# A change to a kernel

A Trainium2 kernel in Tile for eight cores. Each change is traced through the code before it is run; then its result is given, and at the end why.

## The inputs

From the reference program:

~~~python
kernel_name = 'mk_seq_preln_d1_jaxref_r4_c3c013'
~~~

The reference program's inputs, by name, type and shape, before any split over the cores:

~~~text
L0_attn_x: bfloat16 [4, 2048, 512]
L0_attn_time_maa_k: bfloat16 [1, 1, 512]
L0_attn_time_maa_v: bfloat16 [1, 1, 512]
L0_attn_time_maa_r: bfloat16 [1, 1, 512]
L0_attn_time_maa_g: bfloat16 [1, 1, 512]
L0_attn_time_decay: bfloat16 [32, 1]
L0_attn_time_faaaa: bfloat16 [32, 1]
L0_attn_Wr: bfloat16 [512, 512]
L0_attn_Wk: bfloat16 [512, 512]
L0_attn_Wv: bfloat16 [512, 512]
L0_attn_Wg: bfloat16 [512, 512]
L0_attn_Wo: bfloat16 [512, 512]
L0_attn_gamma: bfloat16 [512]
L0_attn_beta: bfloat16 [512]
L0_ffn_W0: bfloat16 [2048, 512]
L0_ffn_bias0: bfloat16 [2048]
L0_ffn_W1: bfloat16 [512, 2048]
L0_ffn_bias1: bfloat16 [512]
~~~

## The kernel

This version passes the check below.

~~~python
from concourse import mybir, bass
BF = mybir.dt.bfloat16
F32 = mybir.dt.float32
I32 = mybir.dt.int32
ALU = mybir.AluOpType
ACT = mybir.ActivationFunctionType
AX = mybir.AxisListType
P = 128
C = 512
NB = 4
NT = 8
H = 32
NF = 16
EPS_LN = 1e-5
EPS_GN = 1e-5 * 144
def input_shard_spec():
    return {}
def kernel(tc, ins, outs):
    nc = tc.nc
    ins = {k: v[tuple(slice(None) for _ in v.shape)] for k, v in ins.items()}
    outs = [o[tuple(slice(None) for _ in o.shape)] for o in outs]
    out = outs[0]
    V, S, G, PE = nc.vector, nc.scalar, nc.gpsimd, nc.tensor
    from contextlib import ExitStack
    with ExitStack() as es:
        sb = es.enter_context(tc.sbuf_pool(name="sb", bufs=1))
        wk = es.enter_context(tc.sbuf_pool(name="wk", bufs=2))
        ps = es.enter_context(tc.psum_pool(name="ps", bufs=1))
        dr = es.enter_context(tc.tile_pool(name="dr", bufs=1, space=bass.MemoryType.DRAM))
        es.enter_context(tc.manual_schedule(engines={mybir.EngineType.Pool}))
        es_early = ExitStack()
        ea = es_early.enter_context(tc.sbuf_pool(name="ea", bufs=1))
        tpb = ps.tile([P, 512], F32, name="tpb")
        half = [0]
        def pmm(name, tag="mm", dt=F32):
            if tag == "tp":
                half[0] ^= 1
                t = tpb[:, 256 * half[0]:256 * half[0] + 256]
                return t if dt == F32 else t.bitcast(dt)
            n = 512 * (1 if dt == F32 else 2)
            return ps.tile([P, n], dt, name=name, tag=tag, bufs={"mm": 3, "sc": 2, "y": 2}[tag])
        def x4(name):
            return ea.tile([P, NB, 512], BF, name=name, tag="x4", bufs=4)
        pid_s = nc.sync.partition_id()
        xf = ins["L0_attn_x"].flatten_outer_dims()
        x = sb.tile([P, NT, C], BF, name="x")
        xh = ea.tile([1, C], BF, name="xh")
        for a, z in ((0, 2), (2, 4), (4, 6), (6, 8)):
            src = xf[bass.ds(pid_s * 1024 + a * P, (z - a) * P), :].rearrange("(t p) c -> p t c", p=P)
            nc.sync.dma_start(x[:, a:z, :], src)
            if a == 0:
                nc.sync.dma_start(xh[:], xf[bass.ds((pid_s * 1024 + 8191) % 8192, 1), :])
        def wT_load(pool, name, nb_out, nb_in):
            t = pool.tile([P, nb_in, nb_out * P], BF, name="wT_" + name)
            nc.sync.dma_start_transpose(t[:], ins[name])
            return t
        td = ins["L0_attn_time_decay"].flatten()
        tdm = ea.tile([8, NB], BF, name="tdm")
        nc.gpsimd.dma_start(tdm[:], td.rearrange("(b h) -> h b", h=8))
        tdu = ea.tile([P, 2, H], BF, name="tdu")
        nc.gpsimd.dma_start(tdu[:, 0, :], td.partition_broadcast(P))
        nc.gpsimd.dma_start(tdu[:, 1, :], ins["L0_attn_time_faaaa"].flatten().partition_broadcast(P))
        vr = ea.tile([16, P], BF, name="vr")
        vr2 = ea.tile([24, P], BF, name="vr2")
        for i, n in enumerate(["time_maa_k", "time_maa_v", "time_maa_r", "time_maa_g"]):
            nc.scalar.dma_start(vr[4 * i:4 * i + 4, :], ins["L0_attn_" + n].flatten().rearrange("(b p) -> b p", p=P))
        wv_nat = x4("wv_nat")
        nc.scalar.dma_start(wv_nat[:], ins["L0_attn_Wv"].rearrange("(o p) c -> p o c", p=P))
        wkT = wT_load(ea, "L0_attn_Wk", 4, 4)
        wrT = wT_load(ea, "L0_attn_Wr", 4, 4)
        wgT = wT_load(ea, "L0_attn_Wg", 4, 4)
        woT = wT_load(sb, "L0_attn_Wo", 4, 4)
        w0T = wT_load(sb, "L0_ffn_W0", NF, 4)
        w1T = wT_load(sb, "L0_ffn_W1", 4, NF)
        first = ExitStack()
        first.enter_context(tc.manual_schedule(engines={mybir.EngineType.PE, mybir.EngineType.Activation, mybir.EngineType.DVE}))
        warm = sb.tile([P, 256], BF, name="warm")
        V.memset(warm[:], 0.5)
        ident = sb.tile([P, P], BF, name="ident")
        V.memset(ident[:], 1.0)
        blk = sb.tile([P, 8, 16], BF, name="blk")
        V.memset(blk[:], 1.0)
        sel = ea.tile([8, P], BF, name="sel")
        V.memset(sel[:], 1.0)
        It = ea.tile([P, 64], BF, name="It")
        V.memset(It[:], 1.0)
        alt = ea.tile([P, 4, 2], F32, name="alt")
        V.memset(alt[:, :, 0:1], 0.0)
        V.memset(alt[:, :, 1:2], 1.0)
        G.affine_select(out=ident[:], in_=ident[:], pattern=[[1, P]], compare_op=ALU.is_equal, fill=0.0, base=0, channel_multiplier=-1)
        G.affine_select(out=blk[:], in_=blk[:], pattern=[[-16, 8], [0, 16]], compare_op=ALU.is_ge, fill=0.0, base=0, channel_multiplier=1)
        G.affine_select(out=blk[:], in_=blk[:], pattern=[[16, 8], [0, 16]], compare_op=ALU.is_ge, fill=0.0, base=15, channel_multiplier=-1)
        G.affine_select(out=sel[:], in_=sel[:], pattern=[[1, P]], compare_op=ALU.is_ge, fill=0.0, base=0, channel_multiplier=-16)
        G.affine_select(out=sel[:], in_=sel[:], pattern=[[-1, P]], compare_op=ALU.is_ge, fill=0.0, base=15, channel_multiplier=16)
        pid_v = nc.vector.partition_id()
        hm = sb.tile([P, 1], F32, name="hm")
        V.tensor_copy(hm[:], alt[:].rearrange("p a b -> p (a b)")[:, bass.ds(pid_v, 1)])
        hmb = ea.tile([1, 1], BF, name="hmb")
        V.tensor_copy(hmb[:], hm[0:1, :])
        cen = ea.tile([P, P], BF, name="cen")
        V.scalar_tensor_tensor(cen[:], blk[:].rearrange("p a b -> p (a b)"), -1.0 / 16, ident[:], ALU.mult, ALU.add)
        par = sb.tile([P, 2], F32, name="par")
        V.tensor_reduce(par[:], blk[:, :, 0:1].rearrange("p (g two) o -> p two (g o)", two=2), AX.X, ALU.add)
        e63 = ea.tile([P, 1], F32, name="e63")
        c64 = ea.tile([P, 17], F32, name="c64")
        ci = ea.tile([P, 64], F32, name="ci")
        Et = ea.tile([P, 64], F32, name="Et")
        for q in range(2):
            r = slice(64 * q, 64 * q + 64)
            G.iota(e63[r, :], [[0, 1]], base=63, channel_multiplier=-1, allow_small_or_imprecise_dtypes=True)
            G.iota(Et[r, :], [[1, 64]], base=-1, channel_multiplier=-1, allow_small_or_imprecise_dtypes=True)
            G.affine_select(out=It[r, :], in_=It[r, :], pattern=[[1, 64]], compare_op=ALU.is_equal, fill=0.0, base=0, channel_multiplier=-1)
        for q in range(2):
            r = slice(64 * q, 64 * q + 64)
            G.affine_select(out=Et[r, :], in_=Et[r, :], pattern=[[1, 64]], compare_op=ALU.is_gt, fill=1e34, base=0, channel_multiplier=-1)
        G.iota(c64[:], [[64, 17]], base=0, channel_multiplier=0, allow_small_or_imprecise_dtypes=True)
        G.iota(ci[:], [[1, 64]], base=0, channel_multiplier=0, allow_small_or_imprecise_dtypes=True)
        v = sb.tile([P, NT, C], BF, name="v")
        nc.gpsimd.dma_start(vr2[0:4, :], ins["L0_attn_gamma"].rearrange("(b p) -> b p", p=P))
        nc.gpsimd.dma_start(vr2[4:8, :], ins["L0_attn_beta"].rearrange("(b p) -> b p", p=P))
        nc.gpsimd.dma_start(vr2[8:24, :], ins["L0_ffn_bias0"].rearrange("(b p) -> b p", p=P))
        b1bc = sb.tile([P, C], BF, name="b1bc")
        nc.gpsimd.dma_start(b1bc[:], ins["L0_ffn_bias1"].partition_broadcast(P))
        def rsqrt_steps(o, var, n, scale, eps, tag):
            v = wk.tile([P, n], F32, name="rs_v" + tag, bufs=2)
            b = wk.tile([P, n], F32, name="rs_b" + tag, bufs=2)
            y = wk.tile([P, n], F32, name="rs_y" + tag, bufs=2)
            y2 = wk.tile([P, n], F32, name="rs_z" + tag, bufs=2)
            yield V.tensor_scalar(v[:], var, 0.5 * scale, 0.5 * eps, ALU.mult, ALU.add)
            yield V.tensor_scalar(y[:].bitcast(I32), v[:].bitcast(I32), -0.5, 1597463007.0 - 4194304.0, ALU.mult, ALU.add)
            for src, dst in ((y[:], y2[:]), (y2[:], o)):
                if n == 1:
                    yield V.tensor_scalar(b[:], src, src, v[:], ALU.mult, ALU.mult)
                    yield V.tensor_scalar(dst, b[:], 1.5, src, ALU.subtract, ALU.mult)
                else:
                    yield V.tensor_tensor(b[:], src, src, ALU.mult)
                    yield V.tensor_tensor(b[:], b[:], v[:], ALU.mult)
                    yield V.scalar_tensor_tensor(dst, b[:], 1.5, src, ALU.subtract, ALU.mult)
        def weave(steps, work):
            work = list(work)
            for _ in steps:
                if work:
                    work.pop(0)()
            for fn in work:
                fn()
        lwrow = ea.tile([P, H], F32, name="lwrow")
        lwP = ea.tile([P, NB], F32, name="lwP")
        kwt = ea.tile([P, H, 16], BF, name="kwt")
        w64 = sb.tile([P, 17, NB], F32, name="w64")
        rwt = sb.tile([P, NB, 64], BF, name="rwt")
        vec = sb.tile([P, 40], F32, name="vec")
        def w64_table():
            for b in range(NB):
                S.activation(w64[:, :, b], c64[:], ACT.Exp, scale=lwP[:, b:b + 1])
        def rw_table():
            for b in range(NB):
                S.activation(rwt[:, b, :], ci[:], ACT.Exp, scale=lwP[:, b:b + 1])
        def late_vectors():
            vt2 = pmm("vt2", "tp", BF)
            PE.transpose(vt2[:, 0:24], vr2[:], ident[0:24, 0:24])
            V.tensor_copy(vec[:, 16:40], vt2[:, 0:24])
        def maa(i, b):
            return vec[:, 4 * i + b:4 * i + b + 1]
        wvT = ea.tile([P, NB, C], BF, name="wvT")
        def wv_centre(b):
            t = pmm("wvp")
            for o in range(4):
                PE.matmul(t[:, o * P:(o + 1) * P], wv_nat[:, o, b * P:(b + 1) * P], cen[:], start=True, stop=True)
            S.copy(wvT[:, b, :], t[:])
        O = 8
        xT = ea.tile([P, NB, 1024 + O], BF, name="xT")
        dT = ea.tile([P, NB, 1024], BF, name="dT")
        mv = ea.tile([P, NT + 1, 2], F32, name="mv")
        rst = ea.tile([P, NT + 1], F32, name="rst")
        V.memset(mv[:, 0, :], 1.0)
        xnh = ea.tile([1, C], BF, name="xnh")
        kT = sb.tile([P, NB, 1024], BF, name="kT")
        Sall = ea.tile([P, 17, NB, 32], F32, name="Sall")
        V.memset(Sall[:, 0], 0.0)
        D = sb.tile([P, 4, 8, 64], BF, name="D")
        xkvs, kvs = {}, {}
        dparts = {}
        def decay_a(g):
            lwg = lwrow[:].rearrange("p (b g q) -> p g b q", b=4, g=4, q=2)[:, g]
            da = wk.tile([P, 4, 2, 64], F32, name="da", tag="f2k", bufs=2)
            Eb = Et[:].unsqueeze(1).unsqueeze(1).to_broadcast([P, 4, 2, 64])
            G.tensor_tensor(da[:], lwg.unsqueeze(3).to_broadcast([P, 4, 2, 64]), Eb, ALU.mult)
            dparts["a", g] = da
        def decay_b(g):
            S.activation(D[:, g], dparts["a", g][:].rearrange("p b q i -> p (b q) i"), ACT.Exp)
        def decay_u(g):
            ug = tdu[:, 1, :].rearrange("p (b g q) -> p g b q", b=4, g=4, q=2)[:, g]
            Ib = It[:].unsqueeze(1).unsqueeze(1).to_broadcast([P, 4, 2, 64])
            ud = ea.tile([P, 4, 2, 64], BF, name="ud", bufs=3)
            G.tensor_tensor(ud[:], ug.unsqueeze(3).to_broadcast([P, 4, 2, 64]), Ib, ALU.mult)
            dparts[g] = ud
        def decay_table(g):
            V.tensor_tensor(D[:, g], D[:, g], dparts[g][:].rearrange("p b q i -> p (b q) i"), ALU.add)
        sts = {}
        def stats_a(i):
            sts[i] = wk.tile([P, 6], F32, name="st", bufs=4)
            V.bn_stats(sts[i][:], x[:, i, :])
        def stats_b(i):
            V.bn_aggr(mv[:, 1 + i, :], sts[i][:])
        def stats(i):
            stats_a(i)
            stats_b(i)
        def halo_stats():
            xq = ea.tile([1, C], BF, name="xq")
            sums = ea.tile([1, 3], F32, name="sums")
            S.activation(xq[:], xh[:], ACT.Copy, accum_out=sums[:, 0:1])
            S.activation(sums[:, 1:2], sums[:, 0:1], ACT.Copy, scale=-1.0 / C)
            S.activation(xq[:], xh[:], ACT.Square, bias=sums[:, 1:2], accum_out=sums[:, 2:3])
            S.activation(mv[0:1, 0, 1:2], sums[:, 2:3], ACT.Copy, scale=1.0 / C)
            S.activation(mv[0:1, 0, 0:1], sums[:, 1:2], ACT.Copy, scale=-1.0)
        def inv_std(q0, q1):
            c0 = 2 * q0 + (1 if q0 else 0)
            c1 = 2 * q1 + 3
            return rsqrt_steps(rst[:, c0:c1], mv[:, c0:c1, 1], c1 - c0, 1.0, EPS_LN, "lhmn"[q0])
        tps = {}
        def ln_apply(i):
            xi = ea.tile([P, C], BF, name="xn", bufs=3)
            V.tensor_scalar(xi[:], x[:, i, :], mv[:, 1 + i, 0:1], rst[:, 1 + i:2 + i], ALU.subtract, ALU.mult)
            tps[i] = xi
        def ln_transpose(q):
            tps["t", q] = tp = pmm("xtp", "mm", BF)
            for j, i in enumerate((2 * q, 2 * q + 1)):
                for b in range(NB):
                    PE.transpose(tp[:, b * 256 + j * P:b * 256 + (j + 1) * P], tps[i][:, b * P:(b + 1) * P], ident[:])
        def ln_copy(q):
            S.copy(xT[:, :, O + q * 256:O + (q + 1) * 256], tps["t", q][:].rearrange("p (b t) -> p b t", b=NB))
        def shift_diff(q, E):
            lo, hi = q * 256, (q + 1) * 256
            E.tensor_tensor(dT[:, :, lo:hi], xT[:, :, O + lo - 1:O + hi - 1], xT[:, :, O + lo:O + hi], ALU.subtract)
        def mix_alloc(q):
            xkv = x4("xkv")
            xkvs[q] = xkv[:, :, 0:256], xkv[:, :, 256:512]
        later = []
        def run_later():
            while later:
                later.pop(0)()
        def k_mix(q):
            lo, hi = q * 256, (q + 1) * 256
            xk = xkvs[q][0]
            na = 2 if q == 0 else 4
            def add(a, z):
                V.tensor_tensor(xk[:, a:z], xk[:, a:z], xT[:, a:z, O + lo:O + hi], ALU.add)
            for b in range(na, NB):
                later.append(lambda b=b: S.activation(xk[:, b, :], dT[:, b, lo:hi], ACT.Copy, scale=maa(0, b)))
            mul = [lambda b=b: V.tensor_scalar(xk[:, b, :], dT[:, b, lo:hi], maa(0, b), None, ALU.mult) for b in range(na)]
            if q:
                return mul + [lambda: add(0, 4)]
            run_later()
            return mul + [lambda: add(0, 2), lambda: add(2, 4)]
        def v_mix(q):
            lo, hi = q * 256, (q + 1) * 256
            for b in range(NB):
                S.activation(xkvs[q][1][:, b, :], dT[:, b, lo:hi], ACT.Copy, scale=maa(1, b))
        def v_add(q):
            lo, hi = q * 256, (q + 1) * 256
            xv = xkvs[q][1]
            G.tensor_tensor(xv, xv, xT[:, :, O + lo:O + hi], ALU.add)
        def k_proj(q, m):
            lo, hi = q * 256, (q + 1) * 256
            t = pmm("kp")
            for mm in range(2):
                for b in range(NB):
                    PE.matmul(t[:, mm * 256:mm * 256 + 256], wkT[:, b, (m + mm) * P:(m + mm + 1) * P], xkvs[q][0][:, b, :], start=(b == 0), stop=(b == NB - 1))
            S.copy(kT[:, m:m + 2, lo:hi], t[:].rearrange("p (m t) -> p m t", m=2))
        def v_proj(q, j):
            i = 2 * q + j
            t = pmm("vp", "sc")
            for b in range(NB):
                PE.matmul(t[:], xkvs[q][1][:, b, j * P:(j + 1) * P], wvT[:, b, :], start=(b == 0), stop=(b == NB - 1))
            S.copy(v[:, i, :], t[:])
        def kw_transpose(i):
            kvs["t", i] = tk = pmm("tk", "tp", BF)
            for b in range(NB):
                PE.transpose(tk[:, b * P:(b + 1) * P], kT[:, b, i * P:(i + 1) * P], ident[:])
        def kw_scale(i):
            kw = wk.tile([P, C], BF, name="kw", bufs=3)
            V.tensor_tensor(kw[:], kvs["t", i][:, 0:C], kwt[:].rearrange("p h n -> p (h n)"), ALU.mult)
            kvs[i] = kw
        def kv_outer(q):
            kvs["kv", q] = kv = [pmm("kv", "y") for _ in range(2)]
            for j in range(2):
                i = 2 * q + j
                for p in range(16):
                    b, g = p // 4, p % 4
                    for h in range(2):
                        r = slice(64 * h, 64 * h + 64)
                        PE.matmul(kv[h][32 * g:32 * g + 32, j * 128 + b * 32:j * 128 + b * 32 + 32], kvs[i][r, 32 * p:32 * p + 32],
                                  v[r, i, 32 * p:32 * p + 32], start=True, stop=True, tile_position=(64 * h, 32 * g))
        def state_steps(q):
            for j in range(2):
                for h in range(2):
                    c = 4 * q + 2 * j + h
                    yield V.tensor_tensor(Sall[:, c + 1], Sall[:, c], w64[:, 1, :].unsqueeze(2).to_broadcast([P, NB, 32]), ALU.mult)
                    yield V.tensor_tensor(Sall[:, c + 1], Sall[:, c + 1], kvs["kv", q][h][:, j * 128:(j + 1) * 128].rearrange("p (b c) -> p b c", b=4), ALU.add)
        rT = sb.tile([P, NB, 1024], BF, name="rT")
        gT = sb.tile([P, NB, 1024], BF, name="gT")
        rg = {}
        def r_mix(hf):
            lo, hi = hf * 512, (hf + 1) * 512
            rg[0, hf] = xr = x4("xr")
            if hf == 0:
                mul = [lambda b=b: V.tensor_scalar(xr[:, b, :], dT[:, b, lo:hi], maa(2, b), None, ALU.mult) for b in range(NB)]
            else:
                mul = [lambda b=b: S.activation(xr[:, b, :], dT[:, b, lo:hi], ACT.Copy, scale=maa(2, b)) for b in range(NB)]
            cut = [(G if b < 2 else V, b, b + 1) for b in range(4)] if hf else ((G, 0, 3), (V, 3, 4))
            return mul + [lambda E=E, a=a, z=z: E.tensor_tensor(xr[:, a:z, :], xr[:, a:z, :], xT[:, a:z, O + lo:O + hi], ALU.add) for E, a, z in cut]
        def g_mix(hf):
            lo, hi = hf * 512, (hf + 1) * 512
            rg[1, hf] = xg = x4("xg")
            mul = [lambda b=b: S.activation(xg[:, b, :], dT[:, b, lo:hi], ACT.Copy, scale=maa(3, b)) for b in range(NB)]
            cut = [(G if b < 2 else V, b, b + 1) for b in range(4)] if hf else ((G, 0, 2), (V, 2, 4))
            return mul + [lambda E=E, a=a, z=z: E.tensor_tensor(xg[:, a:z, :], xg[:, a:z, :], xT[:, a:z, O + lo:O + hi], ALU.add) for E, a, z in cut]
        def run(fns):
            for fn in fns:
                fn()
        def rg_proj(k, hf, m):
            w = wgT if k else wrT
            rg["t", k, hf, m] = t = pmm("rgp")
            for b in range(NB):
                PE.matmul(t[:], w[:, b, m * P:(m + 1) * P], rg[k, hf][:, b, :], start=(b == 0), stop=(b == NB - 1))
        def rg_copy(k, hf, m):
            lo, hi = hf * 512, (hf + 1) * 512
            if k:
                S.activation(gT[:, m, lo:hi], rg["t", k, hf, m][:], ACT.Silu)
            else:
                S.copy(rT[:, m, lo:hi], rg["t", k, hf, m][:])
        wps = pmm("wps", "y")
        def warm_up(n):
            for _ in range(n):
                PE.matmul(wps[:, 0:256], warm[:, 0:P], warm[:], start=True, stop=True)
        warm_up(26)
        halo_stats()
        S.activation(lwrow[:], tdu[:, 0, :], ACT.Exp)
        lp = pmm("lp", "tp")
        PE.matmul(lp[:, 0:NB], sel[:], tdm[:], start=True, stop=True)
        S.activation(lwP[:], lp[:, 0:NB], ACT.Exp)
        stats(0)
        stats(1)
        weave(inv_std(0, 0), [lambda: V.tensor_scalar(lwrow[:], lwrow[:], 1e4, 1e-30, ALU.min, ALU.max),
                              lambda: V.tensor_scalar(lwrow[:], lwrow[:], -1.0, None, ALU.mult),
                              lambda: V.tensor_scalar(lwP[:], lwP[:], 1e4, -1.0, ALU.min, ALU.mult)])
        decay_a(0)
        decay_a(1)
        for b in range(3):
            wv_centre(b)
        S.activation(kwt[:], lwrow[:].unsqueeze(2).to_broadcast([P, H, 16]), ACT.Exp, scale=e63[:])
        ln_apply(0)
        ln_apply(1)
        V.tensor_scalar(xnh[:], xh[:], mv[0:1, 0, 0:1], rst[0:1, 0:1], ALU.subtract, ALU.mult)
        ln_transpose(0)
        hp = pmm("hp", "tp")
        for b in range(NB):
            PE.matmul(hp[:, b:b + 1], xnh[0:1, b * P:(b + 1) * P], hmb[0:1, 0:1], start=True, stop=True)
        ln_copy(0)
        wv_centre(3)
        vt = pmm("vt", "tp", BF)
        PE.transpose(vt[:, 0:16], vr[:], ident[0:16, 0:16])
        warm_up(22)
        stats_a(2)
        V.tensor_copy(xT[:, :, O - 1:O], hp[:, 0:NB].unsqueeze(2))
        stats_a(3)
        V.tensor_copy(vec[:, 0:16], vt[:, 0:16])
        mix_alloc(0)
        shift_diff(0, V)
        stats_b(2)
        stats_b(3)
        km = k_mix(0)
        weave(inv_std(1, 1), km)
        v_mix(0)
        v_add(0)
        decay_u(0)
        decay_u(1)
        ln_apply(2)
        ln_apply(3)
        k_proj(0, 0)
        ln_transpose(1)
        ln_copy(1)
        k_proj(0, 2)
        stats(4)
        stats(5)
        mix_alloc(1)
        weave(inv_std(2, 2), [lambda: shift_diff(1, V)] + k_mix(1))
        v_mix(1)
        v_add(1)
        decay_u(2)
        v_proj(0, 0)
        v_proj(0, 1)
        ln_apply(4)
        ln_apply(5)
        stats(6)
        stats(7)
        kw_transpose(0)
        kw_transpose(1)
        kw_scale(0)
        kw_scale(1)
        decay_b(0)
        k_proj(1, 0)
        ln_transpose(2)
        ln_copy(2)
        k_proj(1, 2)
        w64_table()
        mix_alloc(2)
        weave(inv_std(3, 3), [lambda: shift_diff(2, V)] + k_mix(2))
        v_mix(2)
        v_add(2)
        v_proj(1, 0)
        v_proj(1, 1)
        decay_b(1)
        decay_a(2)
        decay_a(3)
        kw_transpose(2)
        kw_transpose(3)
        kv_outer(0)
        weave(state_steps(0), [lambda: ln_apply(6), lambda: ln_apply(7), lambda: kw_scale(2), lambda: kw_scale(3), lambda: decay_table(0)])
        decay_u(3)
        k_proj(2, 0)
        ln_transpose(3)
        ln_copy(3)
        k_proj(2, 2)
        mix_alloc(3)
        run([lambda: shift_diff(3, V)] + k_mix(3))
        v_mix(3)
        v_add(3)
        v_proj(2, 0)
        kv_outer(1)
        v_proj(2, 1)
        decay_b(2)
        decay_b(3)
        kw_transpose(4)
        kw_transpose(5)
        xr0 = r_mix(0)
        weave(state_steps(1), xr0[:2] + [lambda: kw_scale(4), lambda: kw_scale(5)] + xr0[2:])
        k_proj(3, 0)
        k_proj(3, 2)
        xg0 = g_mix(0)
        v_proj(3, 0)
        rw_table()
        kv_outer(2)
        kw_transpose(6)
        kw_transpose(7)
        v_proj(3, 1)
        weave(state_steps(2), [lambda: None, lambda: kw_scale(6), lambda: kw_scale(7)])
        decay_table(1)
        xg0[0]()
        xg0[1]()
        xg0[4]()
        xg0[2]()
        xg0[3]()
        rg_proj(0, 0, 0)
        rg_copy(0, 0, 0)
        kv_outer(3)
        Sx = ea.tile([P, 9, NB * 32], BF, name="Sx")
        Sme = ea.tile([P, NB * 32], BF, name="Sme")
        V.memset(Sx[:, 0], 0.0)
        weave(state_steps(3), [])
        V.tensor_copy(Sme[:], Sall[:, 16].rearrange("p b c -> p (b c)"))
        xg0[5]()
        xg1 = g_mix(1)
        for m in (1, 2, 3):
            rg_proj(0, 0, m)
            rg_copy(0, 0, m)
        tload = ea.tile([P, 2], F32, name="tload")
        S.activation(tload[:, 0:1], par[:, 0:1], ACT.Silu)
        late_vectors()
        with tc.collective(replica_groups=[list(range(8))], shared_outs=[Sx[:]], sems=1) as cc:
            n = cc.remote_dma_broadcast_einops(Sx[:, 1:9, :], Sme[:], remote_sem=cc.sems[0], repeat="R p f -> S p R f")
            cc.wait_inc(cc.sems[0], n, acquire=[Sx[:]])
        Sin = ea.tile([P, NB, 32], F32, name="Sin")
        sc3 = sb.tile([P, 16, NB, 32], BF, name="sc3")
        sc2s = {}
        def take_state():
            marks["Sin"] = name_of(V.tensor_scalar(Sin[:].rearrange("p b c -> p (b c)"), Sx[:].rearrange("p r f -> p (r f)")[:, bass.ds(pid_v * 128, 128)], hm[:], None, ALU.mult))
        def states_a(c, n, E):
            sc2s[c] = sc2 = ea.tile([P, 4, NB, 32], F32, name="sc2", bufs=1)
            E.tensor_tensor(sc2[:, 0:n], w64[:, c:c + n, :].unsqueeze(3).to_broadcast([P, n, NB, 32]),
                            Sin[:].unsqueeze(1).to_broadcast([P, n, NB, 32]), ALU.mult)
        def states_b(c, n, E):
            E.tensor_tensor(sc3[:, c:c + n], sc2s[c][:, 0:n], Sall[:, c:c + n], ALU.add)
        smask = blk[:].rearrange("p a b -> p (a b)").rearrange("p (g c) -> p g c", g=4)
        x1s, zTs = {}, {}
        marks = {}
        NOSYNC = mybir.DependencyInfo(mybir.DependencyClass.NoSync, mybir.DependencyReason.DATA)
        def name_of(inst):
            return (inst.ins if hasattr(inst, "ins") else inst).name
        def hold(inst, mark):
            if mark in marks:
                tc.add_manual_dep(inst.ins if hasattr(inst, "ins") else inst, marks[mark], NOSYNC, reason="earlier tiles first")
        def attn(i, t0, when=None):
            ts = slice(i * P, (i + 1) * P)
            L = {}
            rTi = rT[:, :, ts].rearrange("p b (q i) -> p b q i", q=2)
            out = []
            def at(key, t):
                def put(fn):
                    out.append((when[key] if when and key in when else t0 + t, fn))
                    return fn
                return put
            for s in range(2):
                @at(f"rAB{s}", -2.4 + 0.6 * s)
                def _(s=s):
                    if s == 0:
                        L["rAB"] = wk.tile([P, NB, 2, 2, 64], BF, name="rAB", bufs=2)
                    if i == 0 or i >= 3:
                        m = V.tensor_scalar(L["rAB"][:, :, :, s, :], rTi, par[:, s:s + 1], None, ALU.mult)
                    else:
                        m = S.activation(L["rAB"][:, :, :, s, :], rTi, ACT.Copy, scale=par[:, s:s + 1])
                    if i >= 4:
                        hold(m, "x2_2")
            @at("rw", -6.0)
            def _():
                L["rw"] = wk.tile([P, NB, 2, 64], BF, name="rw", bufs=2)
                m = G.tensor_tensor(L["rw"][:], rTi, rwt[:].unsqueeze(2).to_broadcast([P, NB, 2, 64]), ALU.mult)
            for gs, t in (((0, 1), 0.0), ((2, 3), 0.8)):
                @at(f"sc{gs[0]}", t)
                def _(gs=gs):
                    for g in gs:
                        L["t", g] = pmm("scp", "sc" if i or gs[0] == 0 else "y")
                    for b in range(NB):
                        for g in gs:
                            for q in range(2):
                                c = 2 * i + q
                                PE.matmul(L["t", g][64 * q:64 * q + 64, b * 128:(b + 1) * 128], kT[32 * g:32 * g + 32, b, c * 64:c * 64 + 64],
                                          L["rAB"][32 * g:32 * g + 32, b, q].rearrange("p a i -> p (a i)"), start=True, stop=True,
                                          tile_position=(32 * g, 64 * q))
            for g in range(4):
                @at(f"m{g}", 0.6 + 0.6 * g)
                def _(g=g):
                    L[g] = a = wk.tile([P, NB, 2, 64], BF, name="attm", bufs=5)
                    m = V.tensor_tensor(a[:].rearrange("p b q i -> p (b q) i"), L["t", g][:].rearrange("p (h i) -> p h i", i=64), D[:, g], ALU.mult)
                    if i >= 4:
                        hold(m, f"x2_{i - 2}")
            @at("sbd", -5.5)
            def _():
                L["sbd"] = sbd = wk.tile([P, 2, NB, 4, 32], BF, name="sbd", bufs=2)
                (G if i >= 2 else V).tensor_tensor(sbd[:].rearrange("p q b g c -> p (q b) g c"),
                                sc3[:, 2 * i:2 * i + 2].rearrange("p q b c -> p (q b) c").unsqueeze(2).to_broadcast([P, 8, 4, 32]),
                                smask.unsqueeze(1).to_broadcast([P, 8, 4, 32]), ALU.mult)
            for gs, t in (((0, 1), 3.2), ((2, 3), 3.8)):
                @at(f"av{gs[0]}", t)
                def _(gs=gs):
                    if gs[0] == 0:
                        L["yp"] = pmm("yp", "y")
                    for g in gs:
                        for b in range(NB):
                            for s in range(2):
                                h = 8 * b + 2 * g + s
                                for q in range(2):
                                    r = slice(64 * q, 64 * q + 64)
                                    PE.matmul(L["yp"][r, h * 16:h * 16 + 16], L[g][r, b, s, :], v[r, i, h * 16:h * 16 + 16], start=(h == 0), stop=False,
                                              tile_position=(64 * q, 64 * q), skip_group_check=True)
            @at("inter", 4.4)
            def _():
                for b in range(NB):
                    for q in range(2):
                        PE.matmul(L["yp"][64 * q:64 * q + 64, b * P:(b + 1) * P], L["rw"][:, b, q],
                                  L["sbd"][:, q, b].rearrange("p g c -> p (g c)"), start=False, stop=True, tile_position=(0, 64 * q),
                                  skip_group_check=True)
            @at("ysq", 4.9)
            def _():
                L["ysq"] = wk.tile([P, C], F32, name="ysq", tag="f2k", bufs=2)
                S.activation(L["ysq"][:], L["yp"][:], ACT.Square)
            @at("ysb", 5.4)
            def _():
                L["ysb"] = wk.tile([P, C], BF, name="ysb", bufs=2)
                marks[f"ysb{i}"] = name_of(S.copy(L["ysb"][:], L["yp"][:]))
            @at("vs", 5.6)
            def _():
                L["vs"] = wk.tile([P, H], F32, name="vs", bufs=2)
                L["rs"] = wk.tile([P, H], F32, name="rs", bufs=2)
                m = V.tensor_reduce(L["vs"][:], L["ysq"][:].rearrange("p (h n) -> p h n", n=16), AX.X, ALU.add)
                if i >= 4:
                    hold(m, f"x2_{i - 1}")
                L["gn"] = rsqrt_steps(L["rs"][:], L["vs"][:], H, 1.0 / 16, EPS_GN, "g")
            for k in range(8):
                at(f"gn{k}", 6.4 + 0.22 * k)(lambda: next(L["gn"]))
            @at("yn", 8.5)
            def _():
                L["yn"] = yn = wk.tile([P, C], BF, name="yn", bufs=2)
                marks[f"yn{i}"] = name_of(V.tensor_tensor(yn[:].rearrange("p (h n) -> p h n", n=16), L["ysb"][:].rearrange("p (h n) -> p h n", n=16),
                                L["rs"][:].unsqueeze(2).to_broadcast([P, H, 16]), ALU.mult))
            @at("gt", 9.2)
            def _():
                L["ty"] = ty = pmm("ty", "tp", BF)
                for b in range(NB):
                    PE.transpose(ty[:, b * P:(b + 1) * P], L["yn"][:, b * P:(b + 1) * P], ident[:])
            for b in range(NB):
                @at(f"zn{b}", 9.7 + 0.35 * b)
                def _(b=b):
                    if b == 0:
                        L["zn"] = wk.tile([P, NB, P], BF, name="zn", bufs=2)
                    S.activation(L["zn"][:, b, :], L["ty"][:, b * P:(b + 1) * P], ACT.Identity, bias=vec[:, 20 + b:21 + b], scale=vec[:, 16 + b:17 + b])
            zcuts = ((0, 2), (2, 4)) if i in (1, 2) else ((0, 4),)
            for a, e in zcuts:
                @at(f"z{a}", 11.2)
                def _(a=a, e=e):
                    if a == 0:
                        L["z"] = wk.tile([P, NB, P], BF, name="z", bufs=2)
                    V.tensor_tensor(L["z"][:, a:e], L["zn"][:, a:e], gT[:, a:e, ts], ALU.mult)
            @at("op", 11.8)
            def _():
                L["o"] = o = pmm("op", "y")
                for b in range(NB):
                    PE.matmul(o[:], L["z"][:, b, :], woT[:, b, :], start=(b == 0), stop=(b == NB - 1))
            @at("x1", 13.0)
            def _():
                L["x1"] = wk.tile([P, C], BF, name="x1", bufs=2)
                V.tensor_tensor(L["x1"][:], L["o"][:], x[:, i, :], ALU.add)
            @at("st", 13.7)
            def _():
                L["st"] = wk.tile([P, 6], F32, name="st2", bufs=2)
                V.bn_stats(L["st"][:], L["x1"][:])
            @at("mv", 14.4)
            def _():
                L["mv"] = wk.tile([P, 2], F32, name="mv2", bufs=2)
                V.bn_aggr(L["mv"][:], L["st"][:])
                L["rs2"] = wk.tile([P, 1], F32, name="rs2", bufs=2)
                L["ln"] = rsqrt_steps(L["rs2"][:], L["mv"][:, 1:2], 1, 1.0, EPS_LN, "2")
            for k in range(6):
                at(f"ln{k}", 14.6 + 0.22 * k)(lambda: next(L["ln"]))
            @at("x1b", 15.5)
            def _():
                x1s[i] = wk.tile([P, C], BF, name="x1b", bufs=5)
                G.tensor_tensor(x1s[i][:], L["x1"][:], b1bc[:], ALU.add)
            @at("x2", 16.7)
            def _():
                L["x2"] = wk.tile([P, C], BF, name="x2", bufs=2)
                marks[f"x2_{i}"] = name_of(V.tensor_scalar(L["x2"][:], L["x1"][:], L["mv"][:, 0:1], L["rs2"][:], ALU.subtract, ALU.mult))
            @at("tz", 17.2)
            def _():
                zTs[i] = wk.tile([P, NB, P], BF, name="zT", bufs=3)
                L["tz"] = tz = pmm("tz", "tp", BF)
                for b in range(NB):
                    PE.transpose(tz[:, b * P:(b + 1) * P], L["x2"][:, b * P:(b + 1) * P], ident[:])
            @at("zt", 17.6)
            def _():
                marks[f"zt{i}"] = name_of(S.copy(zTs[i][:], L["tz"][:, 0:512].rearrange("p (b t) -> p b t", b=NB)))
            return out
        la, pieces, cc = None, None, None
        of = out.flatten_outer_dims().rearrange("(r t p) c -> r t p c", r=8, t=NT)
        NDR = 2
        HALF = (0, 256), (256, 512)
        cuts = {i: HALF if i >= 6 else ((0, C),) for i in range(NT)}
        parts = [(i, c0, c1) for i in range(NT) for c0, c1 in cuts[i]]
        def send(i, ot, c0, c1):
            k = parts.index((i, c0, c1))
            sem = cc.sems[k]
            n = cc.remote_dma_broadcast_einops(pieces[k][:], ot[:, c0:c1], remote_sem=sem, repeat="R p f -> S R p f" if k < NDR else "R p f -> S p R f")
            cc.wait_inc(sem, n, acquire=[pieces[k][:]])
            nc.sync.dma_start(of[:, i] if k < NDR else of[:, i, :, c0:c1].rearrange("r p c -> p r c"), pieces[k][:])
        def ffn(i):
            L = {}
            def up(f):
                if f == 0:
                    L["h"] = la.tile([P, NF, P], BF, name="hT", bufs=3)
                L["t"] = t = pmm("fp")
                for o in range(2):
                    for b in range(NB):
                        PE.matmul(t[:, o * P:(o + 1) * P], w0T[:, b, (f + o) * P:(f + o + 1) * P], zTs[i][:, b, :], start=(b == 0), stop=(b == NB - 1))
                for o in range(2):
                    S.activation(L["h"][:, f + o, :], t[:, o * P:(o + 1) * P], ACT.Gelu, bias=vec[:, 24 + f + o:25 + f + o])
            def down(f, n, c0, c1):
                if f == 0:
                    L["e", c0] = pmm("ep")
                    if c0 == 0:
                        L["ot"] = la.tile([P, C], BF, name="ot", bufs=4)
                for f in range(f, f + n):
                    PE.matmul(L["e", c0][:, c0:c1], L["h"][:, f, :], w1T[:, f, c0:c1], start=(f == 0), stop=(f == NF - 1))
                if f == NF - 1:
                    V.tensor_tensor(L["ot"][:, c0:c1], L["e", c0][:, c0:c1], x1s[i][:, c0:c1], ALU.add)
                    send(i, L["ot"], c0, c1)
            ups = [lambda f=f: up(f) for f in range(0, NF, 2)]
            n = 2 * len(cuts[i])
            return ups, [lambda f=f, c0=c0, c1=c1: down(f, n, c0, c1) for c0, c1 in cuts[i] for f in range(0, NF, n)]
        units = []
        def spread(work, t0, t1):
            for k, fn in enumerate(work):
                units.append((t0 + (t1 - t0) * k / len(work), fn))
        def chain(key, n, t0, dt=0.22):
            return {f"{key}{k}": t0 + dt * k for k in range(n)}
        first_tiles = [
            dict(rAB0=0.0, rAB1=0.3, sc0=0.6, m0=1.0, m1=1.6, sc2=0.7, m2=2.5, m3=3.1, rw=0.15, av0=3.55, av2=3.56, sbd=5.9, inter=5.95,
                 ysq=7.0, ysb=7.5, vs=7.6, **chain("gn", 8, 8.2, 0.2), yn=9.9, gt=10.0, **chain("zn", 4, 10.01, 0.01), z0=10.5, op=11.01, x1=12.6,
                 st=12.7, mv=13.41, **chain("ln", 6, 14.0, 0.1), x1b=15.3, x2=14.91, tz=15.0, zt=15.1),
            dict(rAB0=0.1, rAB1=0.4, sc0=3.45, m0=6.1, m1=6.6, rw=8.1, sc2=8.05, m2=10.7, m3=11.3, sbd=11.9, av0=11.95, av2=12.1,
                 inter=13.9, ysq=14.05, ysb=14.1, vs=14.35, **chain("gn", 8, 15.0, 0.15), yn=16.5, gt=19.75, **chain("zn", 4, 19.76, 0.01), z0=20.25, z2=20.45, op=23.5,
                 x1=25.2, st=25.9, mv=26.5, **chain("ln", 6, 26.7), x1b=25.5, x2=28.0, tz=28.3, zt=28.4),
            dict(rAB0=10.3, rAB1=10.4, sc0=11.92, m0=12.8, m1=13.4, sc2=13.95, rw=13.0, sbd=14.0, m2=14.95, m3=15.2, av0=18.9, av2=18.95,
                 inter=18.97, ysq=18.98, ysb=18.99, vs=19.0, **chain("gn", 8, 19.1, 0.2), yn=21.5, gt=24.1, **chain("zn", 4, 24.11, 0.01), z0=26.54, z2=26.55, op=26.6,
                 x1=29.4, st=30.1, mv=30.8, **chain("ln", 6, 31.0), x1b=30.0, x2=32.3, tz=32.7, zt=32.8),
            dict(rAB0=25.3, rAB1=25.4, sc0=26.0, m0=28.1, m1=28.2, sc2=28.8, rw=28.0, sbd=28.5, m2=32.4, m3=32.5, av0=33.0, av2=33.1,
                 inter=33.2, ysq=34.0, ysb=34.3, vs=34.5)]
        early = dict(rAB0=-4.8, rAB1=-4.2, sc0=-2.6, m0=-2.0, m1=-1.4, sc2=-1.2, m2=-0.8, m3=-0.2)
        for i, t0 in enumerate([0.0, 0.0, 15.7, 28.3, 38.5, 49.0, 59.5, 70.0]):
            units += attn(i, t0, first_tiles[i] if i < 4 else {key: t0 + t for key, t in early.items()})
        units.append((3.0, take_state))
        for c, n, t, E in ((0, 2, 3.05, V), (2, 2, 5.4, G), (4, 4, 5.9, G), (8, 4, 14.2, G), (12, 4, 16.0, G)):
            units += [(t, lambda c=c, n=n, E=E: states_a(c, n, E)), (t + 0.15, lambda c=c, n=n, E=E: states_b(c, n, E))]
        units += list(zip((0.35, 1.0, 2.0, 2.05, 0.36, 1.01, 7.2, 7.21), xg1))
        units += [(0.31, lambda: decay_table(2)), (0.32, lambda: decay_table(3))]
        xr1 = r_mix(1)
        units += list(zip((7.55, 7.56, 7.9, 7.95, 7.8, 7.92, 9.92, 9.93), xr1))
        for k, hf, ts in ((1, 0, (-0.2, 0.8, 2.3, 5.9)), (1, 1, (7.3, 8.1, 9.0, 11.0)), (0, 1, (10.2, 11.5, 14.0, 14.9))):
            for m, t in enumerate(ts):
                units += [(t, lambda k=k, hf=hf, m=m: rg_proj(k, hf, m)), (min(t + (1.5 if t in (5.9, 11.0) else 1.15), 18.0), lambda k=k, hf=hf, m=m: rg_copy(k, hf, m))]
        units.append((13.0, lambda: S.activation(tload[:, 1:2], par[:, 0:1], ACT.Gelu)))
        ups, downs = zip(*[ffn(i) for i in range(NT)])
        units += list(zip((19.0, 19.7, 20.2, 22.6, 23.4, 24.05, 25.3, 26.5), ups[0]))
        spread(downs[0], 27.4, 33.6)
        spread(ups[1], 28.6, 35.5)
        for i, t0, t1 in ((2, 35.5, 46.0), (3, 46.0, 57.0), (4, 57.0, 68.0), (5, 68.0, 79.0), (6, 79.0, 89.5)):
            spread(ups[i], t0, t1)
            spread(downs[i - 1], t0 - 0.7, (t1 if i < 6 else 84.5) - 0.7)
        spread(downs[6], 90.0, 94.0)
        spread(ups[7], 94.0, 98.0)
        spread(downs[7], 98.0, 102.0)
        units.sort(key=lambda u: u[0])
        cces = ExitStack()
        for t, fn in units:
            if t >= 32.9:
                first.close()
            if la is None and t >= 18.15:
                es_early.close()
                la = es.enter_context(tc.sbuf_pool(name="la", bufs=1))
                pieces = [dr.tile([8, P, C], BF, name=f"piece{i}") if i < NDR else la.tile([P, 8, c1 - c0], BF, name=f"piece{i}")
                          for i, (_, c0, c1) in enumerate(parts)]
                cc = cces.enter_context(tc.collective(replica_groups=[list(range(8))], shared_outs=[p[:] for p in pieces], sems=len(parts)))
            fn()
        cces.close()
~~~

## The check

Each version is built for the chip and then run in the instruction-level simulator with its race detector on. The run must end, and the outputs must be finite and agree with the reference within bounds. A version can fail by a data race, a semaphore race, a deadlock, NaN or inf, wrong values, a read of memory that it has not written, or a refusal by the build. The simulator fills memory that was never written with NaN and refuses most reads of bytes that still belong to an earlier tile. Tile gives a tile its slot at its first write; tiles of one tag take their slots in the order in which the code first writes them, while other ready work may be reordered; a deadlock over slots is found when the kernel is built. The race detector takes semaphore waits and drains, with what follows from them, as order. Queue order serves between TensorE's matmuls and transposes, except in the row-tile case below; on another engine it does not order a compute instruction's write after an earlier compute instruction's read, whatever the distance. It also counts as data races, when nothing orders them, two engines on one PSUM bank and 32-partition quadrant, reads included; two matmuls from different row tiles of one tiling mode into one bank and quadrant; and two Pool instructions in which different Q7 cores both read or both write the same 16 partitions, the cores being counted from each operand's start partition. A wait on an engine's compute instruction covers its earlier compute instructions. Most reads of SBUF or PSUM bytes last written under another tensor's name are refused, padding included.

## Change 1, to the kernel above

~~~diff
--- before.py
+++ after.py
@@ -242,13 +242,14 @@
         def k_mix(q):
             lo, hi = q * 256, (q + 1) * 256
             xk = xkvs[q][0]
-            na = 2 if q == 0 else 4
+            na = (2, 3, 4, 4)[q]
             def add(a, z):
                 V.tensor_tensor(xk[:, a:z], xk[:, a:z], xT[:, a:z, O + lo:O + hi], ALU.add)
             for b in range(na, NB):
                 later.append(lambda b=b: S.activation(xk[:, b, :], dT[:, b, lo:hi], ACT.Copy, scale=maa(0, b)))
             mul = [lambda b=b: V.tensor_scalar(xk[:, b, :], dT[:, b, lo:hi], maa(0, b), None, ALU.mult) for b in range(na)]
             if q:
+                run_later()
                 return mul + [lambda: add(0, 4)]
             run_later()
             return mul + [lambda: add(0, 2), lambda: add(2, 4)]
@@ -259,7 +260,8 @@
         def v_add(q):
             lo, hi = q * 256, (q + 1) * 256
             xv = xkvs[q][1]
-            G.tensor_tensor(xv, xv, xT[:, :, O + lo:O + hi], ALU.add)
+            for a, z in ((0, 2), (2, 4)) if q == 0 else ((0, 4),):
+                G.tensor_tensor(xv[:, a:z], xv[:, a:z], xT[:, a:z, O + lo:O + hi], ALU.add)
         def k_proj(q, m):
             lo, hi = q * 256, (q + 1) * 256
             t = pmm("kp")
~~~

### Trace

1. The hunks, in order.
   - `na = (2, 3, 4, 4)[q]`: q=0 keeps 2, q=1 drops from 4 to 3, and q=2 and q=3 keep 4. It touches xk block 3 of quarter 1 and `dT[:, 3, 256:512]`.
   - `run_later()` under `if q:`: the queued ScalarE closures now run inside `k_mix` for q of 1 and above. It touches the list `later`.
   - `v_add`: for q=0 one GpSimd add over `[P, 4, 256]` becomes two over `[P, 2, 256]`. For q≥1 it is one add with slice 0:4. No tag, PSUM bank or named semaphore changes.

2. Which closures does `later` hold?
   - q=0: `range(2, 4)` queues blocks 2 and 3, and the old `run_later()` drains them.
   - q=1: `range(3, 4)` queues block 3, and the new call drains it.
   - q=2 and q=3: `range(4, 4)` is empty, so the call does nothing.
   - The list is empty at each entry, so no stale closure carries over.

3. Is xk of quarter 1 still fully covered? `mul` has three VectorE writes, b=0, 1, 2, and the activation writes b=3. `add(0, 4)` then reads all four blocks in place. By count, each block has one writer before the add. `xkvs[1]` exists, since `mix_alloc(1)` stands before the weave. The operands suit ScalarE: bf16 in SBUF and the `[P, 1]` fp32 scale `maa(0, 3)` = `vec[:, 3:4]`, which is written by `V.tensor_copy(vec[:, 0:16], vt[:, 0:16])` before this point.

4. Has `dT[:, 3, 256:512]` been written when that activation is issued? Its only writer is `shift_diff(1, V)`, with lo=256 and hi=512. The call line is `weave(inv_std(2, 2), [lambda: shift_diff(1, V)] + k_mix(1))`. Python evaluates the arguments before entering `weave`. The list's first item is a lambda that is not yet called; `k_mix(1)` is called at once to form the sum. Inside it `run_later()` emits `S.activation(xk[:, 3, :], dT[:, 3, 256:512], ...)`. Only afterwards does `weave` take its first rsqrt step and pop the lambda that issues the subtract. The read therefore precedes the write in the emitted order.

5. Does quarter 0 show the same order? There `shift_diff(0, V)` is a plain statement ahead of `km = k_mix(0)`, so blocks 2 and 3 of columns 0:256 are written before their activations. Quarter 1 has no such statement.

6. Could dependency tracking put the subtract first? Dependencies follow the order in which accesses are emitted. The later subtract is seen as a write after a read and is made to wait for the activation. So the synchronisation fixes the wrong order on every schedule, and no race arises from it.

7. What do the bytes hold? `dT` is allocated once from `ea`, tag `dT`, one buffer. Its earlier write, `shift_diff(0, V)`, covers columns 0:256 of each block; columns 256:512 are untouched. `ea` is an early pool, and no printed line places an earlier tile there. The activation thus reads 256 never-written columns on 128 partitions. Memory in that state is NaN filled, and Copy with a scale would carry NaN into xk, `kT` and the state. The first event is the unwritten read itself.

8. The `v_add` split for q=0: the two adds cover blocks 0:2 and 2:4, disjoint in the free dimension, with all operands starting at partition 0. The Trainium skill says core k serves partitions 16k to 16k+15, so each core meets only its own partitions in both instructions. `v_mix(0)` writes all four blocks before the adds, and `v_proj(0, j)` reads them after both. Nothing fails here.

9. For q=2 and q=3 the emitted instructions match the earlier ones. The x4 slot order is also kept: the activation now makes xkv(1)'s first write, still after xkv(0)'s and before xkv(2)'s.

10. Weighing: the one fault is the activation of block 3 in quarter 1, emitted ahead of the only writer of its source. It is certain on every schedule. A read of never-written memory is expected first; NaN downstream would be its consequence.

Verdict before the run: it reads memory that it has not written, or goes out of bounds (chance of passing: 3 in 100).

### Result

The version read memory that it had not written, or went out of bounds.

~~~text
concourse.bass_interp.WorkerFailure: Worker process crashed during simulation: 1 (exit code 1), 2 (exit code 1), 3 (exit code 1), 4 (exit code 1), 5 (exit code 1), 6 (exit code 1), 7 (exit code 1), 8 (exit code 1)
Worker 1 raised RuntimeError: Attempt to read data for sbuf tensor dT_207 (id: 43) accessed memory that's uninitialized
(The other workers' errors are in this exception's `raised`, and on stderr.)
~~~

## Trying a fix

Step 4 found this fault: the uninitialized `dT_207` in worker 1's message is `dT`, read at `dT[:, 3, 256:512]` before `shift_diff(1, V)`. The added `run_later()` must become a work item behind that lambda; done inside `k_mix`, this covers every q above 0.

~~~diff
--- before.py
+++ after.py
@@ -250,6 +250,5 @@
             mul = [lambda b=b: V.tensor_scalar(xk[:, b, :], dT[:, b, lo:hi], maa(0, b), None, ALU.mult) for b in range(na)]
             if q:
-                run_later()
-                return mul + [lambda: add(0, 4)]
+                return [run_later] + mul + [lambda: add(0, 4)]
             run_later()
             return mul + [lambda: add(0, 2), lambda: add(2, 4)]
~~~

The weave now calls the subtract, then `run_later`, then the three multiplies and the add, so the ScalarE read follows its writer and the add follows all four blocks. The list holds six items against eight rsqrt steps. For q=2 and q=3 the item does nothing except shift the interleaving in the weave. ScalarE waits once more for VectorE, with no cycle, and the x4 order stays. A fault hidden later in the kernel is the small remaining risk. Chance of passing: 94 in 100.

The patched version passed the check.

The run confirms the deferred drain and the rest of change 1 together; it was not run on a chip. The patch cures the fault and gives up no part of the change. The `v_add` split was not tested alone. The forecast says of q=2 and q=3 that the item shifts "the interleaving in the weave"; only q=2 is woven, and q=3 goes through `run`.

## Why change 1 failed

Python builds a call's arguments before the callee runs, and dependencies follow traced order, so a writer emitted later cannot supply an earlier read. Before the change `na` was 4 for q=1: `later` stayed empty and the multiplies were returned as closures behind the subtract. A chip would be harmed (not run): by the code, the activation multiplies leftover bytes, and block 3 of quarter 1's key mix comes out wrong.

The trace in hindsight. Step 4 decided it, and step 7 supplied the other half, that those columns have no earlier writer. The recounts hold: `later` gets two, one, zero and zero closures for q=0 to 3, and 512 − 256 leaves 256 unwritten columns.

The result bears out step 7 that the unwritten read comes first: the read was refused before any NaN could be reported. Step 8's clearing of the `v_add` split agrees with the patched version, which keeps that split and passes.

To carry over. When work is moved from a returned closure into the body of a function that builds closures, check at each call site whether the writer of its source has already been emitted or is itself still an uncalled closure.
